# A change to a kernel

A Trainium2 kernel in raw Bass. Each change is traced through the code before it is run; then its result is given, and at the end why.

## The inputs

The reference program's inputs, by name, type and shape:

~~~text
x: float32 [128, 64, 128]
ctx_1024: float32 [128, 64, 128]
L0_xattn_w: float32 [1, 1, 128]
L0_xattn_u: float32 [1, 1, 128]
L0_ffn_Ws1: float32 [128, 512]
L0_ffn_bs1: float32 [512]
L0_ffn_Ws2: float32 [256, 128]
L0_ffn_bs2: float32 [128]
L0_ffn_We1: float32 [12, 128, 768]
L0_ffn_be1: float32 [12, 768]
L0_ffn_We2: float32 [12, 384, 128]
L0_ffn_be2: float32 [12, 128]
L0_ffn_Wr: float32 [128, 12]
L0_ffn_br: float32 [12]
~~~

## The kernel

This version passes the check below. Parts that the changes do not touch are left out, as marked.

~~~python
from contextlib import ExitStack
import concourse.bass as bass
from concourse import mybir
ALU = mybir.AluOpType
ACT = mybir.ActivationFunctionType
AX = mybir.AxisListType
F32 = mybir.dt.float32
F16 = mybir.dt.float16
BF16 = mybir.dt.bfloat16
I32 = mybir.dt.int32
U32 = mybir.dt.uint32
PE = mybir.EngineType.PE
P = 128
# ... lines 14 to 17 left out
def xattn_ffn_kernel(nc, x, ctx_in, w, u, Ws1, bs1, Ws2, bs2, We1, be1, We2, be2, Wr, br, out):
    BATCH, T_LEN, C = x.shape
    E = Wr.shape[1]
    N = BATCH * T_LEN
    G = 1024
    J = G // P
    H = G // 2
    JH = H // P
    NG = N // G
# ... lines 27 to 29 left out
    S = 256
    NT = 2 * N // S + E - 1
    CAP = N + S
    ROW = P + 2
    W = 5
    PADROW = E * CAP
    NOWHERE = 1 << 20
    assert C == P and KR == 3 and KS == 2 and NG % 2 == 0 and E == 12 and H % T_LEN == 0
# ... lines 38 to 40 left out
    sorted_d = nc.dram_tensor("sorted_rows", (E * CAP + S, ROW), F32, kind="Internal").ap()
    parts_d = nc.dram_tensor("bias_parts", (3, (E + 1) * C), BF16, kind="Internal").ap()
    y_d = nc.dram_tensor("expert_out", (2 * N, P), F32, kind="Internal").ap()
    yg_d = y_d.rearrange("(g j p k) c -> g p j (k c)", j=J, p=P, k=2)
    with ExitStack() as ctx:
        def sb(name, shape, dt):
            return ctx.enter_context(nc.sbuf_tensor(name, shape, dt))
        def ps(name, shape, dt):
            return ctx.enter_context(nc.psum_tensor(name, shape, dt))
        def sem(name):
            return ctx.enter_context(nc.semaphore(name))
        acc = sb("acc", [P, NG * J, C], F32)
        w1h = sb("w1h", [P, E * 2 * HR], F16)
        w1l = sb("w1l", [P, E * 2 * HR], F16)
        w2 = sb("w2", [P, E * KR, C], F32)
# ... lines 56 to 58 left out
        s2 = sb("s2", [P, KS, C], F32)
# ... lines 60 to 68 left out
        b2s = sb("b2s", [3, (E + 1) * C], BF16)
        ewu = sb("ewu", [P, 2], F32)
        decay = sb("decay", [P, 2 * H + 1], F32)
        identf = sb("identf", [P, P], F32)
        identh = sb("identh", [P, P], F16)
        diagu = sb("diagu", [P, P], F32)
        before = sb("before", [P, P], BF16)
        ones = sb("ones", [P, P], BF16)
        epsc = sb("epsc", [P, 1], F32)
        scale1 = sb("scale1", [P, NG * J], F32)
        bias1 = sb("bias1", [P, NG * J], F32)
        eidx = sb("eidx", [P, E], F32)
        ebase = sb("ebase", [P, E], F32)
        hist = sb("hist", [P, E], BF16)
# ... lines 83 to 92 stand in the diff
        ct = sb("ct", [P, 2, J, C], F32)
        ek = sb("ek", [P, 2, 2, 2, H], F32)
        fw = sb("fw", [P, 2, 2 * H + 1], F32)
        bw = sb("bw", [P, 2, 2 * H + 1], F32)
        nsig = sb("nsig", [P, 2, J, C], F32)
# ... lines 98 to 108 left out
        xn = sb("xn", [P, J, C], F32)
        rows = sb("rows", [P, 2, J, 2, ROW], F32)
# ... lines 111 to 126 left out
        b2f = hidw[0:E + 1, 0:C]
        b2r = hidw[0:E + 1, C:2 * C]
        b2t = hidw[0:E + 1, 2 * C:4 * C].bitcast(BF16)[:, 0:3 * C].rearrange("p (m c) -> p m c", m=3)
        NF = NG // 2 * J
        xnw = xn[:, :, :].rearrange("p j c -> p (j c)")
        first = [xnw[:, b * 16 * NF:(b + 1) * 16 * NF] for b in range(2)]
# ... lines 133 to 141 stand in the diff
        fww = fw[:, :, :].rearrange("p a n -> p (a n)")
        tgl = fww[:, 0:KR * S].rearrange("p (k n) -> p k n", k=KR)
        nsigw = nsig[:, :, :, :].rearrange("p a j c -> p (a j c)")
        tyo = nsigw[:, 0:W * S].rearrange("p (s h c) -> p s h c", s=W, h=2)
        ekw = ek[:, :, :, :, :].rearrange("p a h v n -> p (a h v n)")
        thid = ekw[:, 0:W * KR * S].rearrange("p (s k n) -> p s k n", s=W, k=KR)
# ... lines 148 to 152 left out
        p_rt = ps("p_rt", [P, 512], F32)
        p_g = ps("p_g", [P, H], F32)
        p_a = ps("p_a", [P, H], F32)
        p_y = ps("p_y", [P, H], F32)
        p_lg = p_rt[:, 0:J * E]
# ... lines 158 to 163 stand in the diff
        p_ty = p_y
        passed = sem("passed")
        x_in = [sem(f"x_in{b}") for b in range(2)]
        first_bn = sem("first_bn")
        first_mv = sem("first_mv")
# ... lines 169 to 176 left out
        parts_in = sem("parts_in")
# ... lines 178 to 218 left out
        gl_done = sem("gl_done")
        hid_done = sem("hid_done")
        yp_done = sem("yp_done")
        acc_done = sem("acc_done")
        whi_done = sem("whi_done")
# ... lines 224 to 229 stand in the diff
        t_out = [sem(f"t_out{k}") for k in range(W)]
        txp_done = sem("txp_done")
        tx_done = sem("tx_done")
        tg_done = sem("tg_done")
        ta_done = sem("ta_done")
# ... lines 235 to 242 left out
        SW_LOADS, POOL_CONSTS, DVE_CONSTS, META, TABS = 16 * 10, 18, 11, 3, 4
        LNS = 7
        def grp(i, c):
            return 2 * i + c
        def turn(i, c):
            return i + c // 2 + 1
        def steps(eng, body):
# ... lines 250 to 252 left out
            with eng.Fori(2, NG // 2) as i:
                body(i, 0)
                body(i, 1)
            body(NG // 2, 0)
            body(NG // 2, 1)
            body(NG // 2 + 1, 0)
# ... lines 259 to 266 stand in the diff
        def ifat(eng, i, c, back, sm, value):
            if not isinstance(i, int) or grp(i, c) >= back:
                eng.wait_ge(sm, value)
        def alone(eng):
            eng.sem_inc(passed, 1)
        with nc.Block() as block:
            @block.sync
            def _(sp):
                def loads(i, c):
                    if not stages(i, c)[0]:
# ... lines 277 to 295 left out
                def body(i, c):
                    loads(i, c)
                    if isinstance(i, int) and grp(i, c) in (0, 1):
                        for g in range(grp(i, c) * NG // 2, (grp(i, c) + 1) * NG // 2):
                            sp.dma_start(acc[:, g * J:(g + 1) * J, :], xg_d[g, :, :, :]).then_inc(x_in[grp(i, c)], 16)
                    weights(i, c)
                    if isinstance(i, int) and grp(i, c) == 1:
                        sp.wait_ge(dve_const, DVE_CONSTS)
                        sp.dma_start(parts_d.rearrange("m (e c) -> e m c", c=C), b2t[:, :, :]).then_inc(parts_out, 16)
                        sp.wait_ge(pool_const, POOL_CONSTS)
                        sp.dma_start(sorted_d[PADROW:PADROW + S, :].rearrange("(h p) r -> p h r", p=P),
                                     pad[:, :, :]).then_inc(pad_out, 16)
                        sp.wait_ge(parts_out, 16)
                        sp.dma_start(b2s[:, :], parts_d).then_inc(parts_in, 16)
                    if isinstance(i, int) and grp(i, c) == 2:
# ... lines 311 to 319 stand in the diff
                sp.wait_ge(w2_in, 16)
                for k in range(2):
                    sp.wait_ge(scat[k], 16 * 2 * J * (NG // 2))
            @block.gpsimd
            def _(pool):
                n = [0]
                def const(ins):
                    n[0] += 1
                    ins.then_inc(pool_const, 1)
                def behind(ins):
                    pool.wait_ge(pool_const, n[0])
                    const(ins())
                const(nc.gpsimd.memset(identf[:, :], 0.0))
                behind(lambda: nc.gpsimd.affine_select(out=identf[:, :], in_=identf[:, :], compare_op=ALU.not_equal,
                                                       fill=1.0, base=0, pattern=[[-1, P]], channel_multiplier=1))
                const(nc.gpsimd.memset(identh[:, :], 0.0))
                behind(lambda: nc.gpsimd.affine_select(out=identh[:, :], in_=identh[:, :], compare_op=ALU.not_equal,
                                                       fill=1.0, base=0, pattern=[[-1, P]], channel_multiplier=1))
                const(nc.gpsimd.memset(ones[:, :], 1.0))
                const(nc.gpsimd.memset(before[:, :], 1.0))
                behind(lambda: nc.gpsimd.affine_select(out=before[:, :], in_=before[:, :], compare_op=ALU.is_ge,
                                                       fill=0.0, base=-1, pattern=[[1, P]], channel_multiplier=-1))
                const(nc.gpsimd.memset(epsc[:, :], EPS))
                const(nc.gpsimd.memset(hist[:, :], 0.0))
                const(nc.gpsimd.iota(eidx[:, :], pattern=[[1, E]], base=0, channel_multiplier=0,
                                     allow_small_or_imprecise_dtypes=True))
                const(nc.gpsimd.iota(ebase[:, :], pattern=[[CAP, E]], base=0, channel_multiplier=0,
# ... lines 347 to 353 stand in the diff
                for h in range(2):
                    const(nc.gpsimd.memset(fw[:, h, 0:1], 0.0))
                const(nc.gpsimd.memset(bw[:, :, 2 * H:2 * H + 1], 0.0))
                assert n[0] == POOL_CONSTS
                def chain(sm, base, stat, guessed, v, m, r, guess, scale, bias, sign, free):
                    def small(n, out, in0, in1):
                        if not (isinstance(base, int) and base == 0 and n == 0):
                            pool.wait_ge(sm, base + n)
                            alone(pool)
                        if isinstance(in1, tuple):
                            ins = nc.gpsimd.tensor_scalar(out, in0, in1[0], in1[1], *in1[2:])
                        else:
                            ins = nc.gpsimd.tensor_tensor(out, in0, in1, ALU.mult)
                        ins.then_inc(sm, 1)
                    small(0, v, stat[:, :, 1], (EPS, None, ALU.add))
                    small(1, m, stat[:, :, 0], (-1.0, None, ALU.mult))
# ... lines 370 to 372 left out
                    small(4, r, r, (-0.5 * sign, 1.5 * sign, ALU.mult, ALU.add))
# ... lines 374 to 376 left out
                def firstnorm(b):
# ... lines 378 to 382 left out
                    of = slice(b * NF, (b + 1) * NF)
                    chain(first_step, LNS * b, mv1[b], guessed, lnv1[b], lnm1[b], lnr1[b], lng1[b],
                          scale1[:, of], bias1[:, of], -1.0, lambda: None)
                def secondnorm(i, c):
# ... lines 387 to 392 left out
                    def free():
                        if not isinstance(i, int) or g >= 1:
# ... lines 395 to 398 left out
                def low(i, c):
# ... lines 400 to 402 left out
                    nc.gpsimd.tensor_tensor(rows[:, k, :, 0, C // 2:C].bitcast(F16), xn[:, :, :],
                                            rows[:, k, :, 0, 0:C // 2].bitcast(F16), ALU.subtract).then_inc(lo_done, 1)
                def dispatch(i, c):
# ... lines 406 to 410 left out
                    pool.wait_ge(rows_done, g + 1)
                    alone(pool)
                    for j in range(J):
                        for m in range(2):
                            pool.indirect_dma_start(
# ... lines 416 to 422 stand in the diff
                        low(i, c - 2)
                    if end:
                        secondnorm(i, c - 1)
                    if ffn:
                        dispatch(i, c - 3)
                steps(pool, body)
            @block.scalar
            def _(act):
# ... lines 431 to 443 left out
                def reciprocal(i, c, h):
                    n = 2 * grp(i, c) + h
                    act.wait_ge(den_done, n + 1)
                    if not (isinstance(i, int) and n == 0):
# ... lines 448 to 457 left out
                def gelu(i, c, h, f):
                    n = 4 * grp(i, c) + 2 * h + f
                    act.wait_ge(upg_done, n + 1)
                    if not (isinstance(i, int) and n <= 1):
# ... lines 462 to 486 left out
                def sigmoids(i, c):
                    k, g = c % 2, grp(i, c)
                    if isinstance(i, int) and g % (NG // 2) == 0:
                        act.wait_ge(first_step, LNS * (g // (NG // 2) + 1))
                    ifat(act, i, c, 2, den_done, 2 * (g - 2) + 2)
                    alone(act)
                    for j in range(J):
                        ins = nc.scalar.activation(nsig[:, k, j, :], acc[:, g * J + j, :], ACT.Exp,
                                                   scale=scale1[:, bass.ds(g * J + j, 1)],
                                                   bias=bias1[:, bass.ds(g * J + j, 1)])
                    ins.then_inc(nsig_done, 1)
                def normed(i, c):
                    k, g = c % 2, grp(i, c)
                    act.wait_ge(ln_step, LNS * (g + 1))
                    if isinstance(i, int) and g == 0:
# ... lines 502 to 508 left out
                def high(i, c):
                    k, g = c % 2, grp(i, c)
                    act.wait_ge(xn_done, g + 1)
                    ifat(act, i, c, 2, xTp_done, 2 * (g - 2) + 2)
                    ifat(act, i, c, 2, scat[k], 16 * 2 * J * (turn(i, c) - 1))
                    alone(act)
# ... lines 515 to 521 stand in the diff
                        exps(i, c, 0)
                    if ffn:
                        outx(i, c - 3, 0)
                        outx(i, c - 3, 1)
                    if begin:
                        exps(i, c, 1)
                    if isinstance(i, int) and grp(i, c) in (0, 1):
                        firstguess(grp(i, c))
                    if begin:
                        sigmoids(i, c)
                    if norm:
                        normed(i, c - 2)
                    if begin:
                        reciprocal(i, c, 0)
                    if norm:
                        high(i, c - 2)
                    if end:
                        guess(i, c - 1)
                    if ffn:
# ... lines 541 to 546 left out
                        if end or norm:
# ... lines 548 to 551 left out
            def _(dve):
                n = [0]
                def const(ins, wait=True):
                    n[0] += 1
                    ins.then_inc(dve_const, 1)
                    if wait:
                        dve.wait_ge(dve_const, n[0])
# ... lines 559 to 561 left out
                const(nc.vector.tensor_copy(decay[:, :], ewu[:, 0:1].to_broadcast([P, 2 * H + 1])))
                const(nc.vector.memset(decay[:, 0:2 * H + 1:T_LEN], 0.0), False)
                const(nc.vector.tensor_scalar(diagu[:, :], identf[:, :], ewu[:, 1:2], None, ALU.mult), False)
                const(nc.vector.tensor_scalar(vup[:, :], vcol[:, :], UP, None, ALU.mult), False)
                const(nc.vector.scalar_tensor_tensor(s1l[:, :], s1f[:, :], UP, s1h[:, :], ALU.mult, ALU.subtract), False)
                const(nc.vector.scalar_tensor_tensor(wrl[:, :], wrf[:, :], UP, wrh[:, :], ALU.mult, ALU.subtract), False)
                const(nc.vector.tensor_scalar(b2r[:, :], b2f[:, :], UP, None, ALU.mult))
                const(nc.vector.tensor_copy(b2t[:, 0, :], b2r[:, :]))
                const(nc.vector.tensor_tensor(b2f[:, :], b2r[:, :], b2t[:, 0, :], ALU.subtract))
                const(nc.vector.tensor_copy(b2t[:, 1, :], b2f[:, :]))
                const(nc.vector.tensor_tensor(b2t[:, 2, :], b2f[:, :], b2t[:, 1, :], ALU.subtract))
                assert n[0] == DVE_CONSTS
                def ekv(i, c, h):
                    g = grp(i, c)
                    dve.wait_ge(ek_done, 2 * g + h + 1)
                    nc.vector.tensor_tensor(ek[:, c % 2, h, 0, :], ek[:, c % 2, h, 1, :], p_ct[:, :],
                                            ALU.mult).then_inc(ekv_done, 1)
                def scan(i, c, h):
                    g = grp(i, c)
                    dve.wait_ge(ekv_done, 2 * g + h + 1)
                    ifat(dve, i, c, 1, np_done, 2 * (g - 1) + h + 1)
                    src = ek[:, c % 2, h, :, :].rearrange("p v n -> p (v n)")
                    nc.vector.tensor_tensor_scan(fw[:, h, 1:2 * H + 1], decay[:, 0:2 * H], src, 0.0,
                                                 ALU.mult, ALU.add).then_inc(swept, 1)
                    nc.vector.tensor_tensor_scan(back(bw[:, h, 0:2 * H]), back(decay[:, 1:2 * H + 1]), back(src), 0.0,
                                                 ALU.mult, ALU.add).then_inc(swept, 1)
                    dve.wait_ge(swept, 4 * g + 2 * h + 2)
                    nc.vector.memset(fw[:, h, T_LEN:2 * H + 1:T_LEN], 0.0)
                    nc.vector.memset(bw[:, h, 0:2 * H:T_LEN], 0.0).then_inc(scan_done, 1)
                def back(a):
                    p, (_, m) = a.ap[0], a.ap[-1]
                    return bass.AP(a.tensor, a.offset + m - 1, [list(p), [-1, m]])
                def den(i, c, h):
# ... lines 595 to 597 left out
                    if not (isinstance(i, int) and g == 0 and h == 0):
                        dve.wait_ge(x2_done, 2 * g + h)
                    nc.vector.scalar_tensor_tensor(dens[:, :], nsig[:, k, h * JH:(h + 1) * JH, :].rearrange("p j c -> p (j c)"),
                                                   1.0, p_den[:, :], ALU.add, ALU.mult).then_inc(den_done, 1)
                def add(i, c, h):
# ... lines 603 to 606 left out
                    nc.vector.tensor_tensor(dens[:, :], dens[:, :], rcp[:, :], ALU.mult).then_inc(newton, 1)
                    nc.vector.tensor_tensor(rcp[:, :], p_num[:, :], rcp[:, :], ALU.mult).then_inc(quo_done, 1)
                    dve.wait_ge(quo_done, n + 1)
                    nc.vector.scalar_tensor_tensor(rcp[:, :], dens[:, :], 2.0, rcp[:, :], ALU.subtract, ALU.mult).then_inc(newton, 1)
                    dve.wait_ge(newton, 2 * n + 2)
                    at = acc[:, bass.ds(g * J + h * JH, JH), :].rearrange("p j c -> p (j c)")
                    nc.vector.tensor_tensor(at, at, rcp[:, :], ALU.subtract).then_inc(x2_done, 1)
                def geglu(i, c, h, f):
# ... lines 615 to 619 left out
                    if isinstance(i, int) and n == 0:
                        dve.wait_ge(parts_out, 16)
                    nc.vector.scalar_tensor_tensor(hid[:, h, f, :], p_a[:, :], vup[:, E * 2 * KR + f:E * 2 * KR + f + 1],
                                                   gl[:, f, :], ALU.add, ALU.mult).then_inc(hid_done, 1)
                def addffn(i, c, h):
                    g = grp(i, c)
                    dve.wait_ge(yp_done, 2 * g + h + 1)
                    at = acc[:, bass.ds(g * J + h * JH, JH), :].rearrange("p j c -> p (j c)")
                    nc.vector.scalar_tensor_tensor(at, p_y[:, :], DOWN, at, ALU.mult, ALU.add).then_inc(acc_done, 1)
                def route(i, c):
# ... lines 630 to 632 left out
                    ifat(dve, i, c, 1, tab_step, TABS * g)
                    ifat(dve, i, c, 1, meta_done, META * g)
                    nc.vector.scalar_tensor_tensor(lg[:, :, :], p_lg.rearrange("p (j e) -> p j e", e=E), DOWN,
                                                   brb[:, None, :].to_broadcast([P, J, E]), ALU.mult, ALU.add).then_inc(rt_step, 1)
# ... lines 637 to 646 left out
                    nc.vector.tensor_tensor(diff[:, :], top[:, :, 0], top[:, :, 1], ALU.subtract).then_inc(diff_done, 1)
                    ins.then_inc(rt_step, 1)
                    dve.wait_ge(rt_step, 5 * g + 3)
                    nc.vector.tensor_tensor(oneh[:, :, :, :], topi[:, :, 0:2, None].to_broadcast([P, J, 2, E]),
                                            eidx[:, None, None, :].to_broadcast([P, J, 2, E]),
                                            ALU.is_equal).then_inc(rt_step, 1)
                    dve.wait_ge(rt_step, 5 * g + 4)
                    ifat(dve, i, c, 1, pf_done, g)
                    nc.vector.tensor_tensor(both[:, :, :], oneh[:, :, 0, :], oneh[:, :, 1, :], ALU.add).then_inc(both_done, 1)
                def assign(i, c):
                    k, g = c % 2, grp(i, c)
                    meta = rows[:, k, :, :, :]
                    dve.wait_ge(pf_done, g + 1)
                    nc.vector.tensor_tensor(place[:, :, :], p_pf.rearrange("p (j e) -> p j e", e=E),
                                            ebase[:, None, :].to_broadcast([P, J, E]), ALU.add).then_inc(rt_step, 1)
                    nc.vector.tensor_reduce(seen[:, :], both[:, :, :].rearrange("p j e -> p e j"), AX.X, ALU.add).then_inc(tab_step, 1)
                    nc.vector.tensor_copy(meta[:, :, :, P + 1].bitcast(I32), dest[:, :, :]).then_inc(meta_done, 1)
                    dve.wait_ge(rt_step, 5 * g + 5)
                    nc.vector.tensor_tensor(placed[:, :, :, :], oneh[:, :, :, :],
                                            place[:, :, None, :].to_broadcast([P, J, 2, E]), ALU.mult).then_inc(tab_step, 1)
                    dve.wait_ge(tab_step, TABS * g + 1)
                    nc.vector.tensor_tensor(hist[:, :], hist[:, :], seen[:, :], ALU.add).then_inc(tab_step, 1)
                    dve.wait_ge(meta_done, META * g + 1)
                    nc.vector.tensor_scalar(dest[:, :, :], dest[:, :, :], 2.0 * G, None, ALU.add).then_inc(tab_step, 1)
                    dve.wait_ge(tab_step, TABS * g + 2)
                    with nc.allow_low_precision(reason="a row's number, a whole number below 2**24"):
                        nc.vector.tensor_reduce(slot[:, k, :, :], placed[:, :, :, :], AX.X, ALU.add).then_inc(slot_done, 1)
                def weigh(i, c):
                    k, g = c % 2, grp(i, c)
                    meta = rows[:, k, :, :, :]
                    dve.wait_ge(tdiff_done, g + 1)
                    nc.vector.tensor_scalar(meta[:, :, 0, P], tdiff[:, :], DOWN / 2, DOWN / 2, ALU.mult, ALU.add).then_inc(meta_done, 1)
                    nc.vector.tensor_scalar(meta[:, :, 1, P], tdiff[:, :], -DOWN / 2, DOWN / 2, ALU.mult, ALU.add).then_inc(meta_done, 1)
                def firststats(b):
                    dve.wait_ge(x_in[b], 16 * (NG // 2))
                    alone(dve)
                    for t in range(NF):
                        ins = nc.vector.bn_stats(bns1[b][:, t, :], acc[:, b * NF + t, :])
# ... lines 685 to 687 left out
                    for t in range(NF):
# ... lines 689 to 704 left out
                def weights(i, c):
                    for e in experts(i, c):
                        dve.wait_ge(whi_done, e + 1)
                        nc.vector.scalar_tensor_tensor(w1l[:, e * 2 * HR:(e + 1) * 2 * HR], wst[:, e % 2, :], UP,
                                                       w1h[:, e * 2 * HR:(e + 1) * 2 * HR],
                                                       ALU.mult, ALU.subtract).then_inc(wlo_done, 1)
                def second(i, c):
                    k, g = c % 2, grp(i, c)
# ... lines 713 to 730 stand in the diff
                        den(i, c, 0)
                    if end:
# ... lines 733 to 790 stand in the diff
                pe.wait_ge(pool_const, POOL_CONSTS)
                nc.tensor.transpose(p_vec, vrow[:, :], identf[0:NB, 0:NB]).then_inc(pe_const, 1)
                pe.wait_ge(act_const, 4)
                pe.wait_ge(dve_const, DVE_CONSTS)
                def ctxT(i, c, h):
# ... lines 796 to 798 left out
                    if not (isinstance(i, int) and g == 0 and h == 0):
# ... lines 800 to 802 left out
                    for j in range(JH):
                        ins = nc.tensor.transpose(p_ct[:, j * P:(j + 1) * P], ct[:, k, h * JH + j, :], identf[:, :])
                    ins.then_inc(ctxT_done, 1)
                def sums(i, c, h, v):
# ... lines 807 to 810 left out
                    if not (isinstance(i, int) and n == 0):
                        pe.wait_ge(used, n)
                    for j in range(JH):
                        to = bank[:, j * P:(j + 1) * P]
                        a = v * H + j * P
                        nc.tensor.matmul(to, fw[:, h, a:a + P], identf[:, :], start=True, stop=False)
                        nc.tensor.matmul(to, bw[:, h, a + 1:a + 1 + P], identf[:, :], start=False, stop=False)
# ... lines 818 to 820 left out
                def turnx(i, c, h):
                    k, g = c % 2, grp(i, c)
                    pe.wait_ge(lo_done, g + 1)
                    if not (isinstance(i, int) and g == 0 and h == 0):
                        pe.wait_ge(xT_done, 2 * g + h)
                    for l in range(2):
                        for j in range(JH):
                            ins = nc.tensor.transpose(
                                p_xT[:, l, j * P:(j + 1) * P],
                                rows[:, k, h * JH + j, 0, l * (C // 2):(l + 1) * (C // 2)].bitcast(F16), identh[:, :])
# ... lines 831 to 843 left out
                def prefix(i, c):
# ... lines 845 to 848 left out
                    for j in range(J - 1):
                        nc.tensor.matmul(p_pf[:, (j + 1) * E:J * E], ones[:, :],
                                         both[:, j:j + 1, :].to_broadcast([P, J - 1 - j, E]), start=False, stop=False)
                    nc.tensor.matmul(p_pf, ones[:, :], hist[:, None, :].to_broadcast([P, J, E]),
# ... lines 853 to 858 left out
                def upg(i, c, h, f):
# ... lines 860 to 862 left out
                    if f == 1 and h == 0:
                        pe.wait_ge(ekv_done, min(2 * (g + 3) + 2, 2 * NG) if isinstance(i, int) else 2 * (g + 3) + 2)
                    if not (isinstance(i, int) and n <= 1):
                        pe.wait_ge(gl_done, n - 1)
                    up((p_g, p_ct)[f], HS, i, c, h, f).then_inc(upg_done, 1)
                def upa(i, c, h, f):
                    g = grp(i, c)
                    n = 4 * g + 2 * h + f
                    pe.wait_ge(xT_done, 2 * g + h + 1)
                    if not (isinstance(i, int) and n == 0):
                        pe.wait_ge(hid_done, n)
                    up(p_a, 0, i, c, h, f).then_inc(upa_done, 1)
                def down(i, c, h):
                    g = grp(i, c)
                    pe.wait_ge(hid_done, 4 * g + 2 * h + 2)
                    if not (isinstance(i, int) and g == 0 and h == 0):
                        pe.wait_ge(acc_done, 2 * g + h)
                    else:
                        pe.wait_ge(parts_in, 16)
                    for j in range(JH):
                        to = p_y[:, j * P:(j + 1) * P]
                        for f in range(KS):
                            nc.tensor.matmul(to, hid[:, h, f, j * P:(j + 1) * P], s2[:, f, :], start=(f == 0), stop=False)
# ... lines 886 to 901 stand in the diff
                    if ffn:
                        prefix(i, c - 3)
# ... lines 904 to 909 stand in the diff
                    if ffn:
                        upa(i, c - 3, 0, 1)
# ... lines 912 to 923 stand in the diff
                if not first:
                    which[-1] = fetch(table[0:1, bass.ds(W * i - 1, 1)])[0] if kind == PE else None
                for c in range(W):
                    body(i, c, which, first, last)
            def fetch(values):
                return nc.values_load_multi_w_load_instructions(values, engines=[kind], min_val=low, max_val=high,
                    skip_runtime_bounds_check_because='the table is made of numbers in this range')[1]
            round_of(0, True, False)
            with eng.Fori(1, NT // W - 1) as i:
                round_of(i, False, False)
            round_of(NT // W - 1, False, True)
        assert NT % W == 0
        with nc.Block() as block:
            @block.sync
            def _(sp):
                def body(i, c, row, first, last):
                    if not first:
                        sp.wait_ge(t_out[c], 32 * i)
                    sp.dma_start(tin[:, c, :, :], sorted_d[bass.ds(row[c], S), :].rearrange("(h p) r -> p h r", p=P)
                                 ).then_inc(t_in[c], 16)
                tiles(sp, mybir.EngineType.SP, tileR, 0, PADROW, body)
            @block.tensor
            def _(pe):
                def turnx(i, c):
                    t = W * i + c
                    pe.wait_ge(t_in[c % W], 16 * (i + c // W + 1))
                    if not (isinstance(i, int) and t == 0):
                        pe.wait_ge(tx_done, t)
                    for l in range(2):
                        for h in range(2):
                            ins = nc.tensor.transpose(p_tx[:, 0, l * S + h * P:l * S + (h + 1) * P],
                                                      tin[:, c % W, h, l * (C // 2):(l + 1) * (C // 2)].bitcast(F16),
                                                      identh[:, :])
                    ins.then_inc(txp_done, 1)
                def up(i, c, k, e, first):
# ... lines 959 to 961 left out
                    if not (first and c == 0):
                        pe.wait_ge(thid_done, KR * (t - 1) + k + 1)
                    xh, xl = txT[:, c, 0, :], txT[:, c, 1, :]
                    for bank, off, done in ((p_tg[k], KR + k, tg_done), (p_ta[k], k, ta_done)):
                        to = bank[:, 0:S]
                        cols = bass.ds(e * (2 * HR) + off * P, P)
# ... lines 968 to 970 left out
                def down(i, c, e):
                    t = W * i + c
                    pe.wait_ge(thid_done, KR * t + KR)
                    if not (isinstance(i, int) and t == 0):
                        pe.wait_ge(ty_done, t)
                    for h in range(2):
                        to = p_ty[:, h * P:(h + 1) * P]
                        for k in range(KR):
                            nc.tensor.matmul(to, thid[:, c % W, k, h * P:(h + 1) * P],
                                             w2[:, bass.ds(e * KR + k, 1), :], start=(k == 0), stop=False)
                        ins = nc.tensor.matmul(to, ones[0:3, :], b2s[:, bass.ds(e * C, C)], start=False, stop=True)
                    ins.then_inc(typ_done, 1)
                def body(i, c, expert, first, last):
                    if first and c == 0:
# ... lines 985 to 987 left out
                    up(i, c, 0, e, first)
                    up(i, c, 1, e, first)
                    if not (first and c == 0):
                        down(i, c - 1, expert[c - 1])
                    if not (last and c + 2 >= W):
                        turnx(i, c + 2)
                    up(i, c, 2, e, first)
                    if last and c == W - 1:
                        down(i, c, e)
                tiles(pe, PE, tileE, 0, E - 1, body)
            @block.scalar
            def _(act):
                def outx(i, c, first):
                    t = W * i + c
                    act.wait_ge(txp_done, t + 1)
                    if not (first and c < W):
                        act.wait_ge(ta_done, KR * (t - W) + KR)
                    nc.scalar.activation(txT[:, c % W, :, :], p_tx[:, 0, 0:2 * S].rearrange("p (l n) -> p l n", l=2),
                                         ACT.Copy).then_inc(tx_done, 1)
                def body(i, c, expert, first, last):
                    t, e = W * i + c, expert[c]
                    if first and c == 0:
                        outx(i, 0, first)
                        outx(i, 1, first)
                    for k in range(KR):
                        act.wait_ge(tg_done, KR * t + k + 1)
                        if not (first and c == 0):
                            act.wait_ge(thid_done, KR * (t - 1) + k + 1)
                        alone(act)
                        nc.scalar.activation(tgl[:, k, :], p_tg[k][:, 0:S], ACT.Gelu, scale=DOWN,
                                             bias=vcol[:, bass.ds(e * (2 * KR) + KR + k, 1)]).then_inc(tgl_done, 1)
                        if k == 1 and not (last and c + 2 >= W):
                            outx(i, c + 2, first)
                tiles(act, mybir.EngineType.Activation, tileE, 0, E - 1, body)
            @block.vector
            def _(dve):
# ... lines 1024 to 1032 left out
                def body(i, c, expert, first, last):
                    t, e = W * i + c, expert[c]
                    for k in range(KR):
# ... lines 1036 to 1039 left out
                        nc.vector.scalar_tensor_tensor(thid[:, c, k, :], p_ta[k][:, 0:S],
                                                       vup[:, bass.ds(e * (2 * KR) + k, 1)], tgl[:, k, :],
                                                       ALU.add, ALU.mult).then_inc(thid_done, 1)
# ... lines 1043 to 1048 left out
            def _(pool):
# ... lines 1050 to 1062 left out
                for c in range(W):
                    pool.wait_ge(t_out[c], 32 * (NT // W))
        with nc.Block() as block:
            @block.sync
            def _(sp):
# ... lines 1068 to 1073 left out
                def store(i, c):
                    g = grp(i, c)
                    sp.wait_ge(sum_done, g + 1)
                    sp.dma_start(og_d[g, :, :, :], acc[:, bass.ds(g * J, J), :]).then_inc(out_done, 16)
# ... lines 1078 to 1085 left out
                sp.wait_ge(out_done, 16 * NG)
            @block.vector
            def _(dve):
                with dve.Fori(0, NG // 2) as i:
                    for c in range(2):
                        g = grp(i, c)
                        at = acc[:, bass.ds(g * J, J), :]
                        dve.wait_ge(y_in[c], 16 * (i + 1))
                        nc.vector.tensor_tensor(at, at, ybuf[:, c, :, 0, :], ALU.add).then_inc(add1, 1)
                        dve.wait_ge(add1, g + 1)
                        nc.vector.tensor_tensor(at, at, ybuf[:, c, :, 1, :], ALU.add).then_inc(sum_done, 1)
# ... lines 1097 to 1114 left out
~~~

## The check

Each version is built for the chip and then run in the instruction-level simulator with its race detector on. The run must end, and the outputs must be finite and agree with the reference within bounds. A version can fail by a data race, a semaphore race, a deadlock, NaN or inf, wrong values, a read of memory that it has not written, or a refusal by the build. The simulator fills memory that was never written with NaN and refuses most reads of bytes that still belong to an earlier tile. The race detector takes semaphore waits and drains, with what follows from them, as order. Queue order serves between TensorE's matmuls and transposes, except in the row-tile case below; on another engine it does not order a compute instruction's write after an earlier compute instruction's read, whatever the distance. It also counts as data races, when nothing orders them, two engines on one PSUM bank and 32-partition quadrant, reads included; two matmuls from different row tiles of one tiling mode into one bank and quadrant; and two Pool instructions in which different Q7 cores both read or both write the same 16 partitions, the cores being counted from each operand's start partition. A wait on an engine's compute instruction covers its earlier compute instructions. Most reads of SBUF or PSUM bytes last written under another tensor's name are refused, padding included.

## Change 1, to the kernel above

~~~diff
--- before.py
+++ after.py
@@ -83,10 +83,10 @@
         dest = sb("dest", [P, J, 2], F32)
         pad = sb("pad", [P, 2, ROW], F32)
         counts = sb("counts", [P, E], F32)
-        tab = sb("tab", [1, 8, E], F32)
-        tabi = sb("tabi", [1, 2, E], I32)
-        tilev = sb("tilev", [1, 8, NT], F32)
-        tileno = sb("tileno", [1, NT], F32)
+        tabi = sb("tabi", [P, 2, E], I32)
+        tab = sb("tab", [P, 6, E], F32)
+        tcol = sb("tcol", [P, 6], F32)
+        tileno = sb("tileno", [P, 1], F32)
         tileE = sb("tileE", [1, NT], I32)
         tileR = sb("tileR", [1, NT], I32)
         padat = sb("padat", [1, E], I32)
@@ -133,9 +133,7 @@
         bns1 = [f[:, 0:6 * NF].rearrange("p (t k) -> p t k", k=6) for f in first]
         mv1 = [f[:, 6 * NF:8 * NF].rearrange("p (t k) -> p t k", k=2) for f in first]
         lnl1, lng1, lnv1, lnm1, lnr1 = ([f[:, (8 + k) * NF:(9 + k) * NF] for f in first] for k in range(5))
-        tile3 = bw[:, :, :].rearrange("p a n -> p (a n)")[0:1, 0:NT * E].rearrange("p (t e) -> p t e", e=E)
-        tile3b = bw[:, :, :].rearrange("p a n -> p (a n)")[0:1, 1024:1024 + NT * E].rearrange("p (t e) -> p t e", e=E)
-        assert NT * E <= 1024 and 2 * 16 * NF <= J * C
+        assert NT <= P and 2 * 16 * NF <= J * C
         ctw = ct[:, :, :, :].rearrange("p a j c -> p (a j c)")
         tin = ctw[:, 0:W * 2 * ROW].rearrange("p (s h r) -> p s h r", s=W, h=2)
         txT = hidw[:, 0:W * S].bitcast(F16).rearrange("p (s l n) -> p s l n", s=W, l=2)
@@ -158,6 +156,7 @@
         p_pf = p_rt[:, 128:128 + J * E]
         p_cnt = p_rt[:, 256:256 + E]
         p_vec = p_rt[:, 384:384 + NB]
+        p_tile = p_rt[0:1, 0:2 * P]
         p_tg = [p_ct, p_num, p_den]
         p_ta = [p_g, p_a, p_rt]
         p_tx = p_xT
@@ -224,6 +223,8 @@
         wlo_done = sem("wlo_done")
         cnt_done = sem("cnt_done")
         tab_step = sem("tab_step")
+        tcol_done = sem("tcol_done")
+        trow_done = sem("trow_done")
         tab_done = sem("tab_done")
         padded = sem("padded")
         t_in = [sem(f"t_in{k}") for k in range(W)]
@@ -259,8 +260,8 @@
         def stages(i, c):
             if isinstance(i, int):
                 s = grp(i, c)
-                return s < NG, 1 <= s <= NG, 2 <= s <= NG + 1, 3 <= s <= NG + 2
-            return True, True, True, True
+                return s < NG, 1 <= s <= NG, 2 <= s <= NG + 1, 3 <= s <= NG + 2, 4 <= s
+            return True, True, True, True, True
         def experts(i, c):
             when = {0: (0, 1), 1: (2, 3, 4), 2: (5, 6, 7), NG: (8, 9), NG + 1: (10, 11)}
             return when.get(grp(i, c), ()) if isinstance(i, int) else ()
@@ -311,9 +312,11 @@
                         sp.dma_start(w2[:, :, :], We2.rearrange("e (k p) d -> p (e k) d", p=P)).then_inc(w2_in, 16)
                 steps(sp, body)
                 sp.wait_ge(tab_done, 1)
+                ends = nc.values_load_multi_w_load_instructions(
+                    padat[0:1, :], engines=[mybir.EngineType.SP], min_val=0, max_val=PADROW - S,
+                    skip_runtime_bounds_check_because="a region's first row and a count of at most N rows")[1]
                 for e in range(E):
-                    at = sp.value_load(padat[0:1, e:e + 1], min_val=e * CAP, max_val=e * CAP + N)
-                    sp.dma_start(sorted_d[bass.ds(at, S), :].rearrange("(h p) r -> p h r", p=P),
+                    sp.dma_start(sorted_d[bass.ds(ends[e], S), :].rearrange("(h p) r -> p h r", p=P),
                                  pad[:, :, :]).then_inc(padded, 16)
                 sp.wait_ge(pad_out, 16)
                 sp.wait_ge(padded, 16 * E)
@@ -347,7 +350,7 @@
                                      allow_small_or_imprecise_dtypes=True))
                 const(nc.gpsimd.iota(dest[:, :, :], pattern=[[2 * P, J], [1, 2]], base=0, channel_multiplier=2,
                                      allow_small_or_imprecise_dtypes=True))
-                const(nc.gpsimd.iota(tileno[:, :], pattern=[[1, NT]], base=0, channel_multiplier=0,
+                const(nc.gpsimd.iota(tileno[:, :], pattern=[[1, 1]], base=0, channel_multiplier=1,
                                      allow_small_or_imprecise_dtypes=True))
                 const(nc.gpsimd.memset(pad[:, :, :], 0.0))
                 behind(lambda: nc.gpsimd.memset(pad[:, :, P + 1:P + 2].bitcast(I32), NOWHERE))
@@ -416,7 +419,7 @@
                                 out=sorted_d, out_offset=bass.IndirectOffsetOnAxis(ap=slot[:, k, j, m:m + 1], axis=0),
                                 in_=rows[:, k, j, m, :], in_offset=None).then_inc(scat[k], 16)
                 def body(i, c):
-                    begin, end, norm, ffn = stages(i, c)
+                    begin, end, norm, ffn, tail = stages(i, c)
                     if isinstance(i, int) and grp(i, c) in (0, 1):
                         firstnorm(grp(i, c))
                     if norm:
@@ -515,7 +518,7 @@
                     nc.scalar.activation(rows[:, k, :, 0, 0:C // 2].bitcast(F16), xn[:, :, :],
                                          ACT.Copy).then_inc(hi_done, 1)
                 def body(i, c):
-                    begin, end, norm, ffn = stages(i, c)
+                    begin, end, norm, ffn, tail = stages(i, c)
                     if end:
                         reciprocal(i, c - 1, 1)
                     if begin:
@@ -713,18 +716,23 @@
                     dve.wait_ge(lo_done, g + 1)
                     nc.vector.tensor_copy(rows[:, k, :, 1, 0:C], rows[:, k, :, 0, 0:C]).then_inc(rows_done, 1)
                 def body(i, c):
-                    begin, end, norm, ffn = stages(i, c)
+                    begin, end, norm, ffn, tail = stages(i, c)
                     s = grp(i, c)
                     if end:
                         add(i, c - 1, 1)
                     if begin:
                         ekv(i, c, 0)
+                    if tail:
+                        addffn(i, c - 4, 0)
+                    if begin:
                         scan(i, c, 0)
                     if isinstance(i, int) and s in (0, 1):
                         firststats(s)
                     if begin:
                         ekv(i, c, 1)
                         scan(i, c, 1)
+                    if tail:
+                        addffn(i, c - 4, 1)
                     if ffn:
                         route(i, c - 3)
                     if begin:
@@ -733,58 +741,62 @@
                         stats(i, c - 1)
                     if begin:
                         add(i, c, 0)
+                    if ffn and not begin:
+                        assign(i, c - 3)
                     if ffn:
-                        assign(i, c - 3)
                         weigh(i, c - 3)
+                    if isinstance(i, int) and s == NG + 2:
+                        table()
+                    if ffn:
                         geglu(i, c - 3, 0, 0)
                         geglu(i, c - 3, 0, 1)
                     if begin:
                         den(i, c, 1)
                     if ffn:
                         geglu(i, c - 3, 1, 0)
-                        addffn(i, c - 3, 0)
+                        if begin:
+                            assign(i, c - 3)
                         geglu(i, c - 3, 1, 1)
                     if norm:
                         second(i, c - 2)
                     weights(i, c)
-                    if ffn:
-                        addffn(i, c - 3, 1)
+                def table():
+                    n = [TABS * NG]
+                    def link(ins):
+                        n[0] += 1
+                        ins.then_inc(tab_step, 1)
+                        dve.wait_ge(tab_step, n[0])
+                    def row(k):
+                        return tab[:, k, :]
+                    def col(k):
+                        return tcol[:, k:k + 1]
+                    dve.wait_ge(cnt_done, 1)
+                    link(nc.vector.tensor_copy(counts[:, :], p_cnt))
+                    nc.vector.tensor_tensor(padat[:, :], counts[0:1, :], ebase[0:1, :], ALU.add).then_inc(tab_done, 1)
+                    link(nc.vector.tensor_scalar(tabi[:, 0, :], counts[:, :], float(S - 1), None, ALU.add))
+                    link(nc.vector.tensor_scalar(tabi[:, 1, :], tabi[:, 0, :], S.bit_length() - 1, None,
+                                                 ALU.logical_shift_right))
+                    link(nc.vector.tensor_copy(row(0), tabi[:, 1, :]))
+                    link(nc.vector.memset(row(2), 1.0))
+                    link(nc.vector.tensor_tensor_scan(row(1), row(2), row(0), 0.0, ALU.mult, ALU.add))
+                    link(nc.vector.tensor_tensor(row(3), row(1), row(0), ALU.subtract))
+                    link(nc.vector.scalar_tensor_tensor(row(4), row(3), -float(S), ebase[:, :], ALU.mult, ALU.add))
+                    link(nc.vector.tensor_scalar(row(5), row(1), tileno[:, 0:1], None, ALU.is_le))
+                    link(nc.vector.tensor_reduce(col(2), row(5), AX.X, ALU.add))
+                    link(nc.vector.tensor_scalar(row(2), eidx[:, :], col(2), None, ALU.is_equal))
+                    link(nc.vector.tensor_tensor(row(3), row(2), row(4), ALU.mult))
+                    link(nc.vector.tensor_reduce(col(3), row(3), AX.X, ALU.add))
+                    link(nc.vector.scalar_tensor_tensor(col(4), tileno[:, :], float(S), col(3), ALU.mult, ALU.add))
+                    link(nc.vector.tensor_scalar(col(5), tileno[:, :], -float(S), float(PADROW), ALU.mult, ALU.add))
+                    link(nc.vector.tensor_scalar(col(0), col(2), float(E), None, ALU.is_ge))
+                    link(nc.vector.scalar_tensor_tensor(col(1), col(5), col(0), col(4), ALU.mult, ALU.add))
+                    nc.vector.tensor_scalar(col(0), col(2), float(E - 1), None, ALU.min).then_inc(tcol_done, 1)
+                    dve.wait_ge(trow_done, 1)
+                    nc.vector.tensor_copy(tileE[:, :], p_tile[:, 0:NT]).then_inc(tab_done, 1)
+                    nc.vector.tensor_copy(tileR[:, :], p_tile[:, P:P + NT]).then_inc(tab_done, 1)
                 steps(dve, body)
-                n = [TABS * NG]
-                def link(ins):
-                    n[0] += 1
-                    ins.then_inc(tab_step, 1)
-                    dve.wait_ge(tab_step, n[0])
-                def row(k):
-                    return tab[:, k, :]
-                def trow(k):
-                    return tilev[:, k, :]
-                dve.wait_ge(cnt_done, 1)
-                link(nc.vector.tensor_copy(counts[:, :], p_cnt))
-                link(nc.vector.tensor_scalar(tabi[:, 0, :], counts[0:1, :], float(S - 1), None, ALU.add))
-                link(nc.vector.tensor_scalar(tabi[:, 1, :], tabi[:, 0, :], S.bit_length() - 1, None,
-                                             ALU.logical_shift_right))
-                link(nc.vector.tensor_copy(row(0), tabi[:, 1, :]))
-                link(nc.vector.memset(row(2), 1.0))
-                link(nc.vector.tensor_tensor_scan(row(1), row(2), row(0), 0.0, ALU.mult, ALU.add))
-                link(nc.vector.tensor_tensor(row(3), row(1), row(0), ALU.subtract))
-                link(nc.vector.scalar_tensor_tensor(row(4), row(3), -float(S), ebase[0:1, :], ALU.mult, ALU.add))
-                link(nc.vector.tensor_tensor(tile3[:, :, :], tileno[:, :, None].to_broadcast([1, NT, E]),
-                                             tab[:, 1:2, :].to_broadcast([1, NT, E]), ALU.is_ge))
-                link(nc.vector.tensor_reduce(trow(0), tile3[:, :, :], AX.X, ALU.add))
-                link(nc.vector.tensor_scalar(tileE[:, :], trow(0), float(E - 1), None, ALU.min))
-                link(nc.vector.tensor_tensor(tile3b[:, :, :], eidx[0:1, None, :].to_broadcast([1, NT, E]),
-                                             tilev[:, 0, :, None].to_broadcast([1, NT, E]), ALU.is_equal))
-                link(nc.vector.tensor_tensor(tile3[:, :, :], tile3b[:, :, :], tab[:, 4:5, :].to_broadcast([1, NT, E]),
-                                             ALU.mult))
-                link(nc.vector.tensor_reduce(trow(1), tile3[:, :, :], AX.X, ALU.add))
-                link(nc.vector.tensor_scalar(trow(2), tileno[:, :], float(S), None, ALU.mult))
-                link(nc.vector.tensor_tensor(trow(3), trow(1), trow(2), ALU.add))
-                link(nc.vector.tensor_scalar(trow(4), trow(2), -1.0, float(PADROW), ALU.mult, ALU.add))
-                link(nc.vector.tensor_scalar(trow(5), trow(0), float(E), None, ALU.is_ge))
-                link(nc.vector.tensor_tensor(trow(6), trow(4), trow(5), ALU.mult))
-                link(nc.vector.tensor_tensor(tileR[:, :], trow(3), trow(6), ALU.add))
-                nc.vector.tensor_tensor(padat[:, :], counts[0:1, :], ebase[0:1, :], ALU.add).then_inc(tab_done, 1)
+                for h in range(2):
+                    addffn(NG // 2 - 1, 1, h)
             @block.tensor
             def _(pe):
                 pe.wait_ge(sw_in, SW_LOADS)
@@ -886,16 +898,21 @@
                         ins = nc.tensor.matmul(to, ones[0:3, :], b2s[:, E * C:(E + 1) * C], start=False, stop=True)
                     ins.then_inc(yp_done, 1)
                 def body(i, c):
-                    begin, end, norm, ffn = stages(i, c)
+                    begin, end, norm, ffn, tail = stages(i, c)
                     if begin:
                         ctxT(i, c, 0)
                     if ffn:
                         turnx(i, c - 3, 0)
+                    if tail:
+                        down(i, c - 4, 0)
+                    if ffn:
                         turnx(i, c - 3, 1)
                     if begin:
                         ctxT(i, c, 1)
                     if ffn:
                         router(i, c - 3)
+                    if tail:
+                        down(i, c - 4, 1)
                     if begin:
                         sums(i, c, 0, 1)
                         sums(i, c, 0, 0)
@@ -904,6 +921,8 @@
                         upg(i, c - 3, 0, 0)
                         upa(i, c - 3, 0, 0)
                         upg(i, c - 3, 0, 1)
+                    if isinstance(i, int) and grp(i, c) == NG + 2:
+                        table()
                     if begin:
                         sums(i, c, 1, 1)
                         sums(i, c, 1, 0)
@@ -912,12 +931,17 @@
                         upg(i, c - 3, 1, 0)
                         upa(i, c - 3, 1, 0)
                         upg(i, c - 3, 1, 1)
-                        down(i, c - 3, 0)
                         upa(i, c - 3, 1, 1)
-                        down(i, c - 3, 1)
+                def table():
+                    pe.wait_ge(tab_step, TABS * NG)
+                    nc.tensor.matmul(p_cnt, ones[:, :], hist[:, :], start=True, stop=True).then_inc(cnt_done, 1)
+                    pe.wait_ge(tcol_done, 1)
+                    for k in range(2):
+                        ins = nc.tensor.transpose(p_tile[:, k * P:(k + 1) * P], tcol[:, k:k + 1], identf[:, :])
+                    ins.then_inc(trow_done, 1)
                 steps(pe, body)
-                pe.wait_ge(tab_step, TABS * NG)
-                nc.tensor.matmul(p_cnt, ones[:, :], hist[:, :], start=True, stop=True).then_inc(cnt_done, 1)
+                for h in range(2):
+                    down(NG // 2 - 1, 1, h)
         def tiles(eng, kind, table, low, high, body):
             def round_of(i, first, last):
                 which = {c: v for c, v in enumerate(fetch(table[0:1, bass.ds(W * i, W)]))}
~~~

### Trace

1. Hunks in order.
- Buffers: `tab`, `tabi` get P partitions; `tilev` goes, `tcol` [P,6] comes; `tileno` is [P,1].
- `tile3`/`tile3b` views of `bw` go; the assert becomes `NT <= P`.
- `p_tile` = row 0, columns 0 to 255 of `p_rt`.
- Semaphores `tcol_done`, `trow_done` are added.
- `stages` returns a fifth flag, `4 <= s`; the four visible unpackings change with it.
- SP: one multi-load of `padat` replaces twelve value loads.
- Pool: `tileno` iota is now per partition.
- DVE: `addffn` moves one step later (`c - 4`); in steps with `begin`, `assign` moves behind `weigh` and three `geglu`; `table()` runs at s = NG+2; a final `addffn` pair follows `steps`.
- PE: `down` moves one step later; `table()` runs at s = NG+2; a final `down` pair follows `steps`.

2. Buffers and constants. Does P-wide `tab` lack writers? `row(0)` copies `tabi[:, 1, :]`, written on all partitions from `counts`, itself filled from `p_cnt`; `ones.T @ hist` gives every partition the same totals. `row(2)` is memset before the scan reads it. `tcol` columns 2, 3, 4, 5, 0, 1 are each written before being read. The Pool constant count is unchanged, because one iota replaces one iota. This closes.

3. `table()` arithmetic. Per partition t, `row(5)` is ends <= t and its sum, `col(2)`, is the expert number. `row(2) = eidx == col(2)` selects `row(4)`. For t past the last tile, `col(2)` = 12, the selection is 0, `col(4)` = S*t, `col(5)` = PADROW - S*t, and `col(1)` = PADROW. This equals the old table. Every step up to `col(1)`, the `padat` add apart, is linked by a `tab_step` wait. The `col(0)` rewrite follows the linked read of the old `col(0)`, so it is ordered.

4. `table()` on PE and `p_rt`. Can the `p_cnt` matmul meet DVE in the bank? PE waits `tab_step` at TABS*NG. `assign` raises it four times per group (seen, placed, hist, dest), after `place` has read `p_pf`. At s = NG+2 `begin` is false, so `assign` runs before `table`. The transposes wait for `tcol_done`, which follows the DVE read of `p_cnt`; the DVE copies wait for `trow_done`. A [P,1] fp32 column transposes to [1,P] with `identf`, a fp32 write to PSUM, which is legal. No cycle: before `table`, PE issues only upg 0, upa 0 and upg 1 of that step, whose printed waits need earlier `gl_done` and `hid_done` values. This closes.

5. SP loads. `padat` is written with the first `tab_done` increment; SP waits 1. The two later increments come from the same engine, later in order. The bounds 0 to PADROW - S hold: the last region begins at 11*CAP, and 11*CAP + N = 12*CAP - S. This closes.

6. `addffn`/`down` indices. Steps run s = 0 to NG+2. The tail at s = 4 treats group 0; at s = NG+2, `grp(NG/2+1, -4)` = NG-2; the trailing calls treat `grp(NG//2-1, 1)` = NG-1. All groups occur once. `hid` reuse: `geglu` of group g comes after both `addffn` of g-1 on DVE, and those wait `yp_done`, so `down` has finished reading. This closes.

7. The special case in `down`. Its lines are `if not (isinstance(i, int) and g == 0 and h == 0): pe.wait_ge(acc_done, 2 * g + h)` and `else: pe.wait_ge(parts_in, 16)`. Before, group 0 was reached at s = 3, in `body(1, 1)`, with `i` a Python integer, so the else branch was emitted. Now group 0 is reached at s = 4, which is `body(i, 0)` inside `eng.Fori(2, NG // 2)`, where `i` is a loop value. `isinstance(i, int)` is false, so PE waits `acc_done >= 0`, which is met at once. The trailing call has i = NG//2-1, g = NG-1, so it takes the first branch too. The `parts_in` wait is therefore emitted nowhere in `down`.

8. Does something else order the `b2s` load before `b2s[:, E * C:(E + 1) * C]` is read? SP issues `sp.dma_start(b2s[:, :], parts_d).then_inc(parts_in, 16)` at s = 1. `geglu` waits `parts_out`, which is the DMA before it, not this one. No printed line besides the else branch waits on `parts_in`. Could a later SP DMA's semaphore cover it? The Trainium skill's DMA page says completion is not FIFO per issuing engine, so one on fewer SDMA engines cannot. In time the load has probably landed by step 4, so the bytes would be there, but nothing printed orders them: a race between a DMA write and a TensorE read, unless a left-out line does. A hidden wait on `parts_in` in some PE helper would close it; none is seen.

9. The moved `assign`. It issues the copy of `dest` into `meta` with `meta_done`, later `dve.wait_ge(meta_done, META * g + 1)`, then rewrites `dest` in place. META is 3: one increment from `assign`, two from `weigh`. In the old order, META*g+1 was the copy itself. For g = 0 at s = 3 (`begin` true, taking NG > 3) `weigh` now goes first and takes `meta_done` to 2; the wait for 1 is met before the copy completes.

10. Does another wait cover the copy? Between copy and rewrite stand `rt_step` 5g+5 (that is `place`, issued before the copy) and `tab_step` TABS*g+1 (that is `seen`, also before the copy). Neither reaches it. So `dest + 2G` may be written while the copy still reads `dest`. The check says queue order outside TensorE does not order a write after an earlier read, whatever the distance. This is an unordered write after read on `dest`, in every group whose step has `begin`. It depends on no left-out line, as `assign` and `weigh` are printed whole.

11. Remaining effects of that move. `slot` and `hist` are still produced once per group, and `prefix` of the next step can only wait longer; the values stay the same if instructions run in queue order. `weigh` and the copy write different columns, P and P+1. No deadlock is visible.

12. Weighing. The `dest` race comes first, at s = 3, and rests wholly on printed lines; the lost `parts_in` wait is a second race at s = 4. In the simulator the values would probably be right in both cases, so the race detector should be what reports. The forecast is a data race, first on `dest` between the `meta` copy and the in-place add, with `b2s` behind it.

Verdict before the run: it fails with a data race (chance of passing: 4 in 100).

### Result

The version failed with a semaphore race.

~~~text
SemaphoreRace: The program ends on core 0 but no engine of the core is ordered after these semaphore increments. Wait for each on core 0 before the program ends (a plain Pool drain also waits for Pool's own DMAs):
  semaphore $115 parts_in: SP (I-85) (incremented it to 16)
~~~

## Trying a fix

Steps 7 and 8 found this fault: `parts_in` at 16 from SP (I-85) is the `b2s` load whose wait vanished. PE needs that wait once, at step 3, before the loop; earlier could block SP's own inputs. The `meta_done` slip of steps 9 and 10 is mended too.

~~~diff
--- before.py
+++ after.py
@@ -670,5 +670,5 @@
                     dve.wait_ge(tab_step, TABS * g + 1)
                     nc.vector.tensor_tensor(hist[:, :], hist[:, :], seen[:, :], ALU.add).then_inc(tab_step, 1)
-                    dve.wait_ge(meta_done, META * g + 1)
+                    dve.wait_ge(meta_done, META * g + (META if stages(i, c + 3)[0] else 1))
                     nc.vector.tensor_scalar(dest[:, :, :], dest[:, :, :], 2.0 * G, None, ALU.add).then_inc(tab_step, 1)
                     dve.wait_ge(tab_step, TABS * g + 2)
@@ -933,4 +933,6 @@
                         upg(i, c - 3, 1, 1)
                         upa(i, c - 3, 1, 1)
+                    if isinstance(i, int) and grp(i, c) == 3:
+                        pe.wait_ge(parts_in, 16)
                 def table():
                     pe.wait_ge(tab_step, TABS * NG)
~~~

PE passes `parts_in` at step 3, before the loop holds its first `down`, so the load and its increment are ordered. The `dest` rewrite waits for all three `meta_done` increments where `weigh` goes first, and for one in the last steps, where `assign` goes first; both counts are issued earlier, so no deadlock follows. The remaining risk is another moved count in a left-out line, such as a guard on `dest` or `rows`. A pass is likely. Chance of passing: 84 in 100.

The patched version passed the check.

The run confirms the `parts_in` wait at `grp(i, c) == 3`, which cures the lost order; the patched version was not run on a chip. No run tested the `meta_done` hunk alone, so no run shows its need. It restores the order of the `dest` copy before the rewrite, which the old count gave when `assign` went before `weigh`; by the check's rule on queue order, something has to give that order. That an earlier wait could block SP's inputs rests on left-out lines. The dead else branch in `down` could be removed.

## Why change 1 failed

The deciding rule comes from the message: some engine must be ordered after each such increment before the program ends. Before the change, the else branch of `down` gave that order, because group 0 was met with an integer `i`. The restored wait also orders the load before the reads of `b2s`.

The Trainium skill's DMA page makes the completion semaphore the order an author has, but it also says that an SDMA engine's increment lands only after every earlier write from that engine, so PE's wait for the full `ctx_ld` count of a later SP load has `b2s` landed before `down` reads it. Not run on a chip.

The trace in hindsight. Steps 7 and 8 found the lost wait, with the right loop arithmetic. Step 12 then placed it second and called it only a data race. What went unasked is what an increment with no waiter does at the end: the check lists a semaphore race as a failure of its own, and steps 7 and 8 together, with no printed line left that waits on `parts_in`, already described such an increment. Step 8 judged the bytes of `b2s` and not the semaphore itself. The message does not report the race on the read that step 8 expected.

Steps 9 and 10 found a race on `dest`, which step 12 ranked first. Their count is right: `weigh` runs before `assign` where `begin` holds, so `dve.wait_ge(meta_done, META * g + 1)` can be met without the copy. But the failing run reported no race on `dest`, so step 12's forecast of the first report was wrong. The patched version raises that count in the same try, so its pass does not show whether the detector would ever have objected. The Trainium skill's Vector page describes a pipeline flush after each operation, and adds that a next operation that is not held starts earlier; no run here shows what a chip does with this pair.

Step 4 also has a false "only": before `table`, PE issues in that step `turnx`, `down` of the group before, `router` and `prefix` too, `upa` also waits on `xT_done`, and the second `upg` on `ekv_done`. Its conclusion that there is no deadlock stands, since the patched version keeps that order and the run ended.

To carry over. When a change delays a call by a step in a software pipeline, re-evaluate each `isinstance(i, int)` special case in it: if its first trip moves into `Fori`, list the waits that vanish, and ask whether any engine still waits for that semaphore before the program ends.
